# A change to a kernel

A Trainium2 kernel in Tile. Each change is traced through the code before it is run; then its result is given, and at the end why.

## The inputs

From the reference program:

~~~python
kernel_name = 'mk_hybrid_d1_jaxref_r4_5c62de'
~~~

The reference program's inputs, by name, type and shape:

~~~text
L0_attn_a_x: float32 [4, 512, 512]
L0_attn_a_gamma: float32 [512]
L0_attn_a_beta: float32 [512]
L0_attn_a_W1: float32 [128, 512]
L0_attn_a_b1: float32 [128]
L0_attn_a_W2: float32 [64, 128]
L0_attn_a_b2: float32 [64]
L0_attn_a_W3: float32 [1, 64]
L0_attn_a_b3: float32 [1]
L0_attn_a_Wqkv: float32 [192, 512]
L0_attn_a_bqkv: float32 [192]
L0_attn_a_Wout: float32 [512, 64]
L0_attn_a_bout: float32 [512]
L0_attn_b_W_attn: float32 [512, 1536]
L0_attn_b_W_proj: float32 [512, 512]
L0_attn_b_lambda_q1: float32 [512]
L0_attn_b_lambda_k1: float32 [512]
L0_attn_b_lambda_q2: float32 [512]
L0_attn_b_lambda_k2: float32 [512]
L0_ffn_w_gate_up: float32 [4096, 512]
L0_ffn_w_down: float32 [512, 2048]
~~~

## The kernel

This version passes the check below.

~~~python
import heapq
from contextlib import ExitStack
import numpy as np
import concourse.bass as bass
import concourse.tile as tile
from concourse import mybir
from concourse._compat import with_exitstack
from concourse.masks import make_identity
F32 = mybir.dt.float32
F16 = mybir.dt.float16
I32 = mybir.dt.int32
U32 = mybir.dt.uint32
AF = mybir.ActivationFunctionType
ALU = mybir.AluOpType
AX = mybir.AxisListType
PSUM = bass.MemoryType.PSUM
DRAM = bass.MemoryType.DRAM
B, S, D = 4, 512, 512
NT = S // 128
KK = D // 128
INTER = 2048
NC = INTER // 128
TOPK = 51
ROUNDS = (TOPK + 7) // 8
GROUPS = (13, 13, 13, 12)
EPS = 1e-5
ACT_ROWS = ((1,), (), (), ())
R_BUFS = 6
LEAD = 6
SX = 2.0 ** 10
PK_G, PK_B, PK_B1, PK_B2, PK_W3, PK_B3, PK_M1, PK_M2, PK_N = 0, 4, 8, 9, 10, 11, 12, 13, 14
def _size(dt):
    return 2 if dt == F16 else 4
class Plan:
    STICK = 8.0
    DRAIN = 0.1
    PERIOD = 3.41333
    LAG = {"PE": 0.2, "ACT": 0.135, "DVE": 0.12, "POOL": 0.06, "SP": 0.1}
    class Engine:
        def __init__(self, plan, key, eng):
            self.plan, self.key, self.eng = plan, key, eng
        def __getattr__(self, op):
            return lambda *a, **k: self.plan.add(self.key, self.eng, op, a, k)
    def __init__(self, nc):
        self.tasks, self.tiles, self.tags = [], {}, {}
        E = mybir.EngineType
        self.kinds = {"PE": E.PE, "ACT": E.Activation, "DVE": E.DVE, "POOL": E.Pool, "SP": E.SP}
        engs = (("PE", nc.tensor), ("ACT", nc.scalar), ("DVE", nc.vector), ("POOL", nc.gpsimd), ("SP", nc.sync))
        self.engines = [self.Engine(self, k, e) for k, e in engs]
    @staticmethod
    def free(ap):
        n = 1
        for d in list(ap.shape)[1:]:
            n *= d
        return n
    def cost(self, key, op, a, k):
        free = self.free
        if key == "PE":
            n, m = free(a[0]), free(a[1])
            f32 = a[1].dtype == F32
            if op == "transpose":
                return n / 1200 + 0.0025, 128, 0
            w = 32 if m <= 32 else 64 if m <= 64 else 128
            t = (n / 1200 + 0.0027) * 2 if f32 else n / 2400 + 0.0027
            if w < 128:
                t += 0.024 if f32 else 0.012
            return t, w, (a[0].start_partition() or 0) // w if w < 128 else 0
        if key == "SP":
            return 0.48, 0, 0
        aps = [x for x in a if hasattr(x, "tensor")]
        n = max(free(x) for x in aps)
        ptrs = sum(free(x) == 1 for x in list(a[1:]) + list(k.values()) if hasattr(x, "tensor"))
        psum = any(x.space == PSUM for x in aps)
        if key == "ACT":
            if op == "copy":
                t = 0.04 if psum else 0.08 + (0.29 if n > 600 else 0)
            elif "accum_out" in k:
                t = 0.33 if psum or n < 100 else 0.187
            else:
                t = (0.16 if psum else 0.185) + (0.04 if ptrs >= 2 else 0.0 if ptrs else -0.09)
            t += n / 1200
        elif key == "DVE":
            fast = op in ("tensor_scalar", "tensor_copy") and not psum
            if op == "reciprocal":
                t = 0.055 + n * 0.0064
            elif op in ("max_index", "match_replace"):
                t = 0.673
            elif op == "bn_aggr":
                t = 0.095
            elif op == "tensor_reduce" and not psum and list(a[1].ap)[-1][0] != 1:
                t = 0.06 + n * 0.00173
            elif fast and n == 1:
                t = 0.125 if ptrs >= 2 else 0.065
            else:
                t = 0.07 + n / (1920 if fast else 960)
                t += 0.06 * (ptrs if fast else op == "scalar_tensor_tensor" and ptrs > 0)
        elif op == "memset":
            t = 0.07 + n / 1200
        else:
            t = {"indirect_dma_start": 1.25, "affine_select": 0.4, "partition_all_reduce": 0.5, "tensor_tensor": 0.3 + 0.2 * n}[op]
        return t, 0, 0
    @staticmethod
    def span(ap):
        item = _size(ap.dtype)
        dims = list(ap.ap)
        lo = ap.offset
        if ap.space == DRAM:
            return 0, 1, lo * item, (lo + sum(s * (n - 1) for s, n in dims) + 1) * item
        p0 = ap.start_partition()
        lo -= p0 * dims[0][0] if lo >= dims[0][0] and dims[0][0] else 0
        return p0, p0 + ap.shape[0], lo * item, (lo + sum(s * (n - 1) for s, n in dims[1:]) + 1) * item
    def add(self, key, eng, op, a, k):
        i = len(self.tasks)
        deps, tiles = set(), []
        outs = [a[0]] + ([k["accum_out"]] if "accum_out" in k else [])
        ins = [x for x in list(a[1:]) + [v for n, v in k.items() if n != "accum_out"]]
        ins = [x.ap if isinstance(x, bass.IndirectOffsetOnAxis) else x for x in ins]
        for write, group in ((False, ins), (True, outs)):
            for x in group:
                if not hasattr(x, "tensor"):
                    continue
                name = x.tensor.name
                t = self.tiles.get(name)
                if t is None:
                    tag = getattr(x.tensor, "cap_key", None)
                    if tag is not None:
                        bufs = x.tensor.bufs or x.tensor.tag_meta.bufs
                        self.tags.setdefault(tag, [bufs, []])[1].append(name)
                    t = self.tiles[name] = {"tag": tag, "hist": [], "tasks": set()}
                tiles.append(name)
                r = self.span(x)
                keep = []
                for h in t["hist"]:
                    (p0, p1, b0, b1), j, w = h
                    hit = p0 < r[1] and r[0] < p1 and b0 < r[3] and r[2] < b1
                    if hit and (w or write):
                        if j != i:
                            deps.add(j)
                        if write and r[0] <= p0 and p1 <= r[1] and r[2] <= b0 and b1 <= r[3]:
                            continue
                    keep.append(h)
                keep.append((r, i, write))
                t["hist"] = keep
                t["tasks"].add(i)
        cost, width, col = self.cost(key, op, a, k)
        self.tasks.append((key, eng, op, a, k, deps, set(tiles), cost, width, col))
    def run(self, rank, edges, pre, tags, back=False, stick=0.0):
        tasks = self.tasks
        n = len(tasks)
        tags = {k: (b, list(reversed(t))) for k, (b, t) in tags.items()}
        left = {m: len(t["tasks"]) for m, t in self.tiles.items()}
        tagged = {m: t["tag"] for m, t in self.tiles.items()}
        waits = [pre[i] + sum(tagged[m] is not None for m in t[6]) for i, t in enumerate(tasks)]
        ready = [0.0] * n
        start = [0.0] * n
        freed = {m: 0.0 for m in self.tiles}
        now = {k: 0.0 for k in self.kinds}
        queue = 0.0
        able = {k: [] for k in self.kinds if k != "PE"}
        wide = {128: [], 64: [], 32: []}
        soon = {k: [] for k in self.kinds}
        for i in range(n):
            if not waits[i]:
                heapq.heappush(soon[tasks[i][0]], (0.0, i))
        order = []
        mode, cols, alle = 128, {}, 0.0
        win, busy, upto, slow = 0, 0.0, 0.0, False
        P = self.PERIOD
        def settle(i, t):
            if t > ready[i]:
                ready[i] = t
            waits[i] -= 1
            if not waits[i]:
                heapq.heappush(soon[tasks[i][0]], (ready[i], i))
        def place(tag, t):
            if tags[tag][1]:
                for j in self.tiles[tags[tag][1].pop()]["tasks"]:
                    settle(j, t)
        for tag, (bufs, _) in tags.items():
            for _ in range(bufs):
                place(tag, 0.0)
        while len(order) < n:
            best = None
            for k in self.kinds:
                if k == "PE" and (wide[128] or wide[64] or wide[32]) or k != "PE" and able[k]:
                    t = now[k]
                elif soon[k]:
                    t = max(now[k], soon[k][0][0])
                else:
                    continue
                if best is None or t < best[0]:
                    best = (t, k)
            t, k = best
            while soon[k] and soon[k][0][0] <= t:
                i = heapq.heappop(soon[k])[1]
                heapq.heappush(wide[tasks[i][8]] if k == "PE" else able[k], (rank[i], i))
            if k == "PE":
                w = min((h[0][0] - (stick if m == mode else 0.0), m) for m, h in wide.items() if h)[1]
                i = heapq.heappop(wide[w])[1]
                cost, _, col = tasks[i][7:]
                if back:
                    cost *= w / 128
                    end = now[k] = t + cost
                else:
                    if w != mode:
                        t = max(t, alle + self.DRAIN)
                        mode, cols = w, {}
                    t = max(t, cols.get(col, 0.0))
                    while win < int(t / P):
                        slow = busy < 0.58 * P or slow and busy < 0.75 * P
                        win += 1
                        busy = max(0.0, min(upto, (win + 1) * P) - win * P)
                    end = cols[col] = t + cost * (2 if slow else 1)
                    lo, hi = max(t, upto), end + 0.16
                    if hi > upto:
                        busy += max(0.0, min(hi, (win + 1) * P) - lo)
                        upto = hi
                    alle = max(alle, end)
                    now[k] = end if w == 128 else t + 0.0035
            else:
                i = heapq.heappop(able[k])[1]
                end = now[k] = t + tasks[i][7]
                if self.xfer[i] and not back:
                    queue = max(queue, t + 1.35) + self.xfer[i]
                    end = max(queue, t + 1.6 + self.xfer[i])
            order.append(i)
            start[i] = t
            for j, lag in edges[i]:
                settle(j, end + lag)
            for m in tasks[i][6]:
                freed[m] = max(freed[m], end)
                left[m] -= 1
                if not left[m] and tagged[m] is not None:
                    place(tagged[m], freed[m] + 0.2)
        return order, start, max(max(now.values()), alle)
    def issue(self, tc, rounds=5):
        tasks = self.tasks
        n = len(tasks)
        after, before = [[] for _ in range(n)], [[] for _ in range(n)]
        npre, nsuc = [0] * n, [0] * n
        self.xfer = [0.0] * n
        for i, t in enumerate(tasks):
            if t[2] == "dma_start":
                self.xfer[i] = self.free(t[3][0]) * t[3][0].shape[0] * _size(t[3][0].dtype) / 300e3
        for j, t in enumerate(tasks):
            for i in t[5]:
                k, kj = tasks[i][0], t[0]
                lag = 0.0 if k == kj == "PE" else self.LAG[k] + (0.05 if kj in ("PE", "POOL") else 0.0)
                if tasks[i][2] == "indirect_dma_start":
                    lag = 1.5
                after[i].append((j, lag))
                before[j].append((i, lag + (1.6 + self.xfer[i] if self.xfer[i] else 0.0)))
                npre[j] += 1
                nsuc[i] += 1
        rank, t = [], 0.0
        for task in tasks:
            rank.append(t)
            if task[0] == "PE":
                t += task[7] * task[8] / 128
        best = None
        for r in range(rounds + 1):
            key = {m: min(rank[i] for i in t["tasks"]) for m, t in self.tiles.items()}
            tags = {k: (b, sorted(ms, key=key.get) if r else ms) for k, (b, ms) in self.tags.items()}
            order, start, length = self.run(rank, after, npre, tags, stick=self.STICK)
            if best is None or length < best[0]:
                best = (length, order)
            if r == rounds:
                break
            end = [start[i] + tasks[i][7] for i in range(n)]
            key = {m: max(end[i] for i in t["tasks"]) for m, t in self.tiles.items()}
            tags = {k: (b, sorted(ms, key=key.get, reverse=True)) for k, (b, ms) in self.tags.items()}
            _, bs, _ = self.run([-e for e in end], before, nsuc, tags, True)
            rank = [-(bs[i] + tasks[i][7]) for i in range(n)]
        order = best[1]
        with tc.manual_schedule(engines=set(self.kinds.values())):
            for i in order:
                _, eng, op, a, k = tasks[i][:5]
                getattr(eng, op)(*a, **k)
@with_exitstack
def hybrid_block(ctx: ExitStack, tc: tile.TileContext, I, out):
    nc = tc.nc
    plan = Plan(nc)
    T, A, V, P, SP = plan.engines
    ps = ctx.enter_context(tc.tile_pool(name="ps", bufs=3, space=PSUM))
    dram = ctx.enter_context(tc.tile_pool(name="dram", bufs=1, space=DRAM))
    cpool = ctx.enter_context(tc.tile_pool(name="const", bufs=1))
    pp = ctx.enter_context(tc.tile_pool(name="pairs", bufs=2))
    fp = ctx.enter_context(tc.tile_pool(name="ffn", bufs=2))
    def const(name, shape, dt=F32, pool=None):
        return (pool or cpool).tile(shape, dt, name=name, tag=name)
    def zt(name):
        return ps.tile([128, 512], F32, name=name, tag="z", bufs=7)
    def pzt(name):
        return ps.tile([128, 512], F32, name=name, tag="z", bufs=7)
    def simt(name):
        return ps.tile([128, 512], F32, name=name, tag="sim", bufs=1)
    def acct(name):
        return ps.tile([128, 512], F32, name=name, tag="z", bufs=7)
    def wtmp(name):
        return fp.tile([128, 512], F32, name=name, tag="pt", bufs=5)
    def mm(o, l, r, st, sp):
        T.matmul(o, l, r, start=st, stop=sp)
    ident = const("ident", [128, 128])
    make_identity(nc, ident)
    ones = const("ones", [128, 128])
    P.memset(ones, 1.0)
    ebase = const("ebase", [128, 2])
    P.memset(ebase, float(np.float32(np.e)))
    sel = const("sel", [64, NT, 128], F16)
    SP.dma_start(sel, I["sel"])
    pk = const("pk", [128, PK_N])
    SP.dma_start(pk, I["pk"])
    ab1 = const("ab1", [128, 1])
    wout = const("wout", [65, D])
    SP.dma_start(wout, I["wout"])
    w2t = const("w2t", [128, 64])
    SP.dma_start(w2t, I["w2t"])
    xa_d = [dram.tile([128, NT, D], F32, name=f"xa{b}", tag=f"xa{b}") for b in range(B)]
    kv_d = [dram.tile([S, 128], F32, name=f"kv{b}", tag=f"kv{b}") for b in range(B)]
    wf_d = [dram.tile([128, 2, 1536], F16, name=f"wf{c}", tag=f"wf{c}") for c in range(NC)]
    wx_d = [dram.tile([128, 2, 2, 512], F16, name=f"wx{c}", tag=f"wx{c}") for c in range(8)]
    pw = const("pw", [128, 5])
    ipw = const("ipw", [128, 5])
    sc = const("sc", [128, 16])
    s_gu, s_d, s_a, s_p, s_w = (sc[:, i : i + 1] for i in range(5))
    c_tanh, c_down, c_exp, c_proj, c_kv, w_up, w_dn, c_nexp = (sc[:, i : i + 1] for i in range(5, 13))
    w2s = const("w2s", [128, 2, 64], F16)
    w2f = const("w2f", [128, 64])
    def top(dst, src, n):
        w = fp.tile([128, 4, 128], F32, name="diag", tag="ft", bufs=2)
        z = zt("top")
        for i in range(n):
            V.tensor_scalar(w[:, i, :], ident, src[:, i : i + 1], None, ALU.mult)
        mm(z[:, 0 : n * 128], ones, w[:, 0:n, :], True, True)
        V.tensor_reduce(dst, z[:, 0 : n * 128].rearrange("p (a n) -> p a n", n=128), AX.X, ALU.max)
    def pow2(dst, src, n):
        top(dst, src, n)
        d = dst.bitcast(I32)
        V.tensor_scalar(dst, dst, 1e-36, None, ALU.max)
        V.tensor_scalar(d, d, 0x7F800000, 1, ALU.bitwise_and, ALU.logical_shift_right)
        V.tensor_scalar(d, d, 127 << 22, None, ALU.add)
        V.tensor_scalar(d, d, 0x7F800000, None, ALU.bitwise_and)
    def rsqrt(y, x, u):
        yi = y.bitcast(I32)
        V.tensor_scalar(yi, x.bitcast(I32), 1, None, ALU.logical_shift_right)
        V.tensor_scalar(yi, yi, -1, 0x5F3759DF, ALU.mult, ALU.add)
        for _ in range(4):
            V.tensor_tensor(u, y, y, ALU.mult)
            V.scalar_tensor_tensor(u, u, -0.5, x, ALU.mult, ALU.mult)
            V.scalar_tensor_tensor(y, u, 1.5, y, ALU.add, ALU.mult)
    def prep_w2():
        b1 = pk[:, PK_B1 : PK_B1 + 1]
        V.scalar_tensor_tensor(ab1, b1, -1.0, b1, ALU.mult, ALU.max)
        j2 = fp.tile([128, 64], F32, name="j2", tag="ft", bufs=2)
        n1 = const("n1", [128, 1], pool=fp)
        A.activation(j2, w2t, AF.Square, accum_out=n1)
        pow2(pw[:, 4:5], n1, 1)
        V.reciprocal(ipw[:, 4:5], pw[:, 4:5])
        V.tensor_scalar(s_w, ipw[:, 4:5], 2.0 ** 12, None, ALU.mult)
        V.tensor_scalar(w_up, ipw[:, 4:5], 2.0 ** 26, None, ALU.mult)
        V.tensor_scalar(w_dn, pw[:, 4:5], 2.0 ** -26, None, ALU.mult)
        wn = fp.tile([128, 64], F32, name="w2n", tag="ft", bufs=2)
        V.tensor_scalar(wn, w2t, s_w, -1.0, ALU.mult, ALU.mult)
        V.tensor_copy(w2s[:, 0, :], wn)
        V.tensor_tensor(w2s[:, 1, :], wn, w2s[:, 0, :], ALU.subtract)
        V.tensor_scalar(w2f, w2t, s_w, None, ALU.mult)
    def prep_scales():
        n2 = const("n2", [128, 68], pool=fp)
        loads = [I["wgu"][t * 128 : (t + 1) * 128] for t in range(32)]
        loads += [I["wdn"][t * 128 : (t + 1) * 128, q * 512 : (q + 1) * 512] for t in range(4) for q in range(4)]
        loads += [I["wat"][t * 128 : (t + 1) * 128] for t in range(12)]
        loads += [I["wpr"][t * 128 : (t + 1) * 128] for t in range(4)]
        for i, src in enumerate(loads):
            w = wtmp(f"wn{i}")
            SP.dma_start(w, src)
            A.activation(w, w, AF.Square, accum_out=n2[:, i : i + 1])
            yield 0.5
        V.tensor_reduce(n2[:, 64:68], n2[:, 32:48].rearrange("p (t q) -> p t q", q=4), AX.X, ALU.add)
        nm = const("nm4", [128, 4], pool=fp)
        for k, (lo, hi) in enumerate(((0, 32), (64, 68), (48, 60), (60, 64))):
            V.tensor_reduce(nm[:, k : k + 1], n2[:, lo:hi], AX.X, ALU.max)
        pow2(pw[:, 0:4], nm, 4)
        V.reciprocal(ipw[:, 0:4], pw[:, 0:4])
        for k, e in enumerate((9, 12, 9, 12)):
            V.tensor_scalar(sc[:, k : k + 1], ipw[:, k : k + 1], 2.0 ** e, None, ALU.mult)
        p = [pw[:, i : i + 1] for i in range(4)]
        V.tensor_scalar(c_tanh, p[0], 2.0 ** -20, None, ALU.mult)
        V.tensor_scalar(c_down, p[0], p[0], 2.0 ** -16, ALU.mult, ALU.mult)
        V.tensor_scalar(c_down, c_down, p[1], None, ALU.mult)
        V.tensor_scalar(c_proj, p[2], p[3], 2.0 ** -21, ALU.mult, ALU.mult)
        V.tensor_scalar(c_proj, c_proj, 0.8, None, ALU.mult)
    def prep_lambda():
        yield 0
        dt_ = fp.tile([128, 2], F32, name="ldot", tag="ldot", bufs=1)
        for i in range(2):
            lv = [wtmp(f"lam{i}_{j}") for j in range(2)]
            for j in range(2):
                k = 2 * j + i
                SP.dma_start(lv[j], I["lam"][:, k * D : (k + 1) * D].to_broadcast([128, D]))
            V.tensor_tensor(lv[0], lv[0], lv[1], ALU.mult)
            V.tensor_reduce(dt_[:, i : i + 1], lv[0], AX.X, ALU.add)
        ev = fp.tile([128, 2], F32, name="lexp", tag="lexp", bufs=1)
        P.tensor_tensor(ev, ebase, dt_, ALU.pow)
        lm = fp.tile([128, 4], F32, name="lmv", tag="lmv", bufs=1)
        lam, nlam, mx, ic = (lm[:, i : i + 1] for i in range(4))
        V.tensor_tensor(lam, ev[:, 0:1], ev[:, 1:2], ALU.subtract)
        V.tensor_scalar(lam, lam, 0.2, None, ALU.add)
        V.tensor_scalar(nlam, lam, -1.0, None, ALU.mult)
        V.tensor_tensor(mx, lam, nlam, ALU.max)
        V.tensor_scalar(mx, mx, 1.0, None, ALU.max)
        V.tensor_scalar(mx.bitcast(I32), mx.bitcast(I32), 0x7F800000, None, ALU.bitwise_and)
        V.reciprocal(ic, mx)
        V.scalar_tensor_tensor(c_kv, pk[:, PK_M2 : PK_M2 + 1], nlam, pk[:, PK_M1 : PK_M1 + 1], ALU.mult, ALU.add)
        V.tensor_scalar(c_kv, c_kv, ic, 2.0 ** -16, ALU.mult, ALU.mult)
        V.tensor_scalar(c_exp, pw[:, 2:3], pw[:, 2:3], 2.0 ** -11, ALU.mult, ALU.mult)
        V.tensor_scalar(c_exp, c_exp, mx, None, ALU.mult)
        V.tensor_scalar(c_nexp, c_exp, -1.0, None, ALU.mult)
    def split(name, hi, lo, src, s):
        w = fp.tile([128, 512], F32, name=name, tag="pt", bufs=5)
        SP.dma_start(w, src)
        A.activation(hi, w, AF.Copy, scale=s)
        V.scalar_tensor_tensor(lo, w, s, hi, ALU.mult, ALU.subtract)
    def layernorm(name, src, dst, tiles):
        n, t0 = len(tiles), tiles[0]
        st = fp.tile([128, n, 6], F32, name=name + "st", tag="lnst", bufs=2)
        mv = fp.tile([128, n, 2], F32, name=name + "mv", tag="lnmv", bufs=2)
        rs = fp.tile([128, 4, n], F32, name=name + "rs", tag="lnrs", bufs=2)
        for i, t in enumerate(tiles):
            V.bn_stats(st[:, i, :], src[:, t, :])
        for i in range(n):
            V.bn_aggr(mv[:, i, :], st[:, i, :])
        V.tensor_scalar(rs[:, 0, :], mv[:, :, 1], EPS, SX ** -2.0, ALU.add, ALU.mult)
        rsqrt(rs[:, 1, :], rs[:, 0, :], rs[:, 3, :])
        V.scalar_tensor_tensor(rs[:, 2, :], mv[:, :, 0], -1.0, rs[:, 1, :], ALU.mult, ALU.mult)
        for i, t in enumerate(tiles):
            A.activation(dst[:, t, :], src[:, t, :], AF.Identity, scale=rs[:, 1, i : i + 1], bias=rs[:, 2, i : i + 1])
    st_a = {}
    def phase_a(b):
        x = bigt(f"x{b}")
        if b == 0:
            for t in range(NT):
                SP.dma_start(x[:, t], I["x"][b, t * 128 : (t + 1) * 128])
        else:
            SP.dma_start(x, I["x"][b].rearrange("(t p) d -> p t d", p=128))
        wa = bigt(f"wa{b}", (128, 1472))
        SP.dma_start(wa, I["wa"])
        w1t = wa[:, 0:512].rearrange("p (k n) -> p k n", k=KK)
        wqkv = wa[:, 512:1280].rearrange("p (k n) -> p k n", k=KK)
        bqkv = wa[:, 1280:1472]
        xl = bigt(f"xl{b}")
        xa = bigt(f"xs{b}")
        st = fp.tile([128, NT, 6], F32, name=f"ln0_{b}st", tag="lnst", bufs=2)
        mv = fp.tile([128, NT, 2], F32, name=f"ln0_{b}mv", tag="lnmv", bufs=2)
        rs = fp.tile([128, 8, NT], F32, name=f"ln0_{b}rs", tag="lnrs", bufs=2)
        n = 2 if b == 0 else NT
        for t0 in range(0, NT, n):
            ts = range(t0, t0 + n)
            a, c, r1, r, nb, na = (rs[:, i, t0 : t0 + n] for i in range(6))
            for t in ts:
                V.bn_stats(st[:, t, :], x[:, t, :])
                V.bn_aggr(mv[:, t, :], st[:, t, :])
            mean, var = mv[:, t0 : t0 + n, 0], mv[:, t0 : t0 + n, 1]
            V.tensor_scalar(a, var, EPS, None, ALU.add)
            V.scalar_tensor_tensor(c, a, EPS, var, ALU.mult, ALU.add)
            rsqrt(rs[:, 2:4, t0 : t0 + n], rs[:, 0:2, t0 : t0 + n], rs[:, 6:8, t0 : t0 + n])
            V.scalar_tensor_tensor(nb, mean, -1.0, r, ALU.mult, ALU.mult)
            for t in ts:
                if b == 0 and t % 2:
                    V.tensor_scalar(xl[:, t, :], x[:, t, :], mv[:, t, 0:1], rs[:, 3, t : t + 1], ALU.subtract, ALU.mult)
                else:
                    A.activation(xl[:, t, :], x[:, t, :], AF.Identity, scale=rs[:, 3, t : t + 1], bias=rs[:, 4, t : t + 1])
            yield 0
            V.scalar_tensor_tensor(na, mean, -1.0, r1, ALU.mult, ALU.mult)
            V.tensor_scalar(r1, r1, 1.0, None, ALU.add)
            for t in ts:
                V.tensor_scalar(xa[:, t, :], x[:, t, :], rs[:, 2, t : t + 1], rs[:, 5, t : t + 1], ALU.mult, ALU.add)
            yield 0
        SP.dma_start(xa_d[b], xa)
        xn = bigt(f"xnT{b}", (128, KK, S))
        for k in range(KK):
            tp = zt(f"xt{b}_{k}")
            for t in range(NT):
                T.transpose(tp[:, t * 128 : (t + 1) * 128], xl[:, t, k * 128 : (k + 1) * 128], ident)
            gk, bk = pk[:, PK_G + k : PK_G + k + 1], pk[:, PK_B + k : PK_B + k + 1]
            if b == 0 and k % 2:
                V.tensor_scalar(xn[:, k, :], tp, gk, bk, ALU.mult, ALU.add)
            else:
                A.activation(xn[:, k, :], tp, AF.Identity, scale=gk, bias=bk)
            yield 1
        hp = zt(f"hp{b}")
        for k in range(KK):
            mm(hp, w1t[:, k, :], xn[:, k, :], k == 0, k == KK - 1)
        m1 = pp.tile([128, 8], F32, name=f"hm{b}", tag="hm", bufs=3)
        V.tensor_reduce(m1[:, 0:1], hp, AX.X, ALU.max, apply_absolute_value=True)
        V.tensor_tensor(m1[:, 0:1], m1[:, 0:1], ab1, ALU.add)
        top(m1[:, 1:2], m1[:, 0:1], 1)
        V.tensor_scalar(m1[:, 1:2], m1[:, 1:2], 1e-18, None, ALU.max)
        V.tensor_scalar(m1[:, 1:2].bitcast(I32), m1[:, 1:2].bitcast(I32), 0x7F800000, None, ALU.bitwise_and)
        V.reciprocal(m1[:, 2:3], m1[:, 1:2])
        V.tensor_scalar(m1[:, 3:4], m1[:, 2:3], 2.0 ** 14, None, ALU.mult)
        V.tensor_scalar(m1[:, 4:5], m1[:, 2:3], w_up, pk[:, PK_B2 : PK_B2 + 1], ALU.mult, ALU.mult)
        V.tensor_scalar(m1[:, 5:6], m1[:, 1:2], w_dn, pk[:, PK_W3 : PK_W3 + 1], ALU.mult, ALU.mult)
        V.tensor_scalar(m1[:, 6:7], m1[:, 3:4], pk[:, PK_B1 : PK_B1 + 1], None, ALU.mult)
        tr = bigt(f"ht{b}", (128, 2, S))
        hc = pp.tile([128, 2, S], F32, name=f"h32{b}", tag="hw", bufs=4)
        A.activation(hc[:, 0, :], hp, AF.Copy, scale=m1[:, 3:4])
        A.activation(hc[:, 1, :], hp, AF.Identity, scale=m1[:, 3:4], bias=m1[:, 6:7])
        V.tensor_scalar(tr.bitcast(I32), hc.bitcast(I32), -8192, None, ALU.bitwise_and)
        hw = pp.tile([128, 2, S], F32, name=f"hw{b}", tag="hw", bufs=4)
        hv = hw.bitcast(F16).rearrange("p a (n t) -> p a n t", t=2)
        A.copy(hv[:, :, :, 1], tr)
        V.tensor_tensor(hv[:, :, :, 0], hc, tr, ALU.subtract)
        yield 4
        zp = zt(f"zp{b}")
        av = hw[:, 1, :].bitcast(F16).rearrange("p (g s k t) -> p g s k t", s=2, k=16, t=2)
        for n, (w, t) in enumerate(((0, 0), (1, 1), (0, 1))):
            for s in range(2):
                mm(zp[64 * s : 64 * s + 64, 0:256], w2s[:, w, :], av[:, :, s, :, t], n == 0, n == 2)
        zb = pp.tile([128, 256], F32, name=f"zb{b}", tag="zb", bufs=2)
        V.tensor_scalar(zb, zp[:, 0:256], -1.0, m1[:, 4:5], ALU.mult, ALU.add)
        w3 = pp.tile([128, 47], F32, name=f"w3{b}", tag="w3", bufs=3)
        P.memset(w3, 0.0)
        V.tensor_copy(w3[0:64, 15:16], m1[0:64, 5:6])
        V.tensor_copy(w3[64:128, 31:32], m1[64:128, 5:6])
        q = pp.tile([128, NT, 64], F32, name=f"q{b}", tag="q", bufs=3)
        kv = fp.tile([128, NT, 128], F32, name=f"kvs{b}", tag="pt", bufs=5)
        for t in range(NT):
            qp = zt(f"qp{b}_{t}")
            for k in range(KK):
                mm(qp[:, 0:192], xn[:, k, t * 128 : (t + 1) * 128], wqkv[:, k, :], k == 0, k == KK - 1)
            V.tensor_tensor(q[:, t, :], qp[:, 0:64], bqkv[:, 0:64], ALU.add)
            V.tensor_tensor(kv[:, t, :], qp[:, 64:192], bqkv[:, 64:192], ALU.add)
            yield 1
        SP.dma_start(kv_d[b].rearrange("(t p) e -> p t e", p=128), kv)
        st_a[b] = (hw, zb, w3, q, hc, m1)
    sims = {}
    row = [0]
    topks = []
    def pair_group(b, it, k, g):
        hw, zb, _, _, h32, m1 = st_a[b]
        i1 = it * 128 + g * 32 + k
        m = pp.tile([128, 2, S], F32, name=f"m{b}_{i1}", tag="m", bufs=3)
        z = acct(f"z{b}_{i1}") if b == 0 and g % 2 else pzt(f"z{b}_{i1}")
        r = pp.tile([128, S], F32, name=f"r{b}_{i1}", tag="r", bufs=R_BUFS)
        if g in ACT_ROWS[b]:
            for s in range(2):
                i = i1 + 16 * s
                A.activation(m[:, s, :], h32[:, 0, :], AF.Relu, scale=-1.0, bias=h32[:, 1, i : i + 1])
                mm(z[64 * s : 64 * s + 64, :], w2f, m[:, s, :], True, True)
            bias = m1[:, 4:5]
        else:
            V.tensor_scalar(m[:, 0, :], hw[:, 0, :], hw[:, 1, i1 : i1 + 1], None, ALU.min)
            V.tensor_scalar(m[:, 1, :], hw[:, 0, :], hw[:, 1, i1 + 16 : i1 + 17], None, ALU.min)
            mv = m.bitcast(F16).rearrange("p a (n t) -> p a n t", t=2)
            for n, (w, t) in enumerate(((0, 0), (1, 1), (0, 1))):
                for s in range(2):
                    mm(z[64 * s : 64 * s + 64, :], w2s[:, w, :], mv[:, s, :, t], n == 0, n == 2)
            c = it * 64 + g * 16 + k
            bias = zb[:, c : c + 1]
        A.activation(r, z, AF.Relu, bias=bias)
        return r
    sims_open = {}
    def pair_sums(b, it, k, rr):
        w3 = st_a[b][2]
        if k == 0:
            sims_open[0] = simt(f"sim{b}_{it}")
        sim = sims_open[0]
        for g in range(4):
            mm(sim[32 * g : 32 * g + 32, :], w3[:, 15 - k : 47 - k], rr[g], k == 0, k == 15)
        if k < 15:
            return
        s = pp.tile([128, S], F32, name=f"sims{b}_{it}", tag="sims", bufs=2)
        A.activation(s, sim, AF.Identity, bias=pk[:, PK_B3 : PK_B3 + 1])
        dg = s[:, it * 128 : (it + 1) * 128]
        P.affine_select(dg, dg, [[-1, 128]], ALU.not_equal, 0.0, base=0, channel_multiplier=1)
        sims[b, it] = s
        topks.append([topk_tile(b, it), row[0], b])
    aos = {}
    def topk_tile(b, it):
        s = sims.pop((b, it))
        idx = pp.tile([128, 8 * ROUNDS], U32, name=f"idx{b}_{it}", tag="idx")
        vm = pp.tile([128, 8 * ROUNDS], F32, name=f"vm{b}_{it}", tag="vm")
        for r in range(ROUNDS):
            sl = slice(8 * r, 8 * r + 8)
            V.max(vm[:, sl], s)
            V.max_index(idx[:, sl], vm[:, sl], s)
            if r + 1 < ROUNDS:
                V.match_replace(s, vm[:, sl], s, -3.0e38)
            yield 0.7
        q = st_a[b][3][:, it, :]
        sc_ = pp.tile([128, TOPK, 32], F32, name=f"sc{b}_{it}", tag="sc", bufs=1)
        gs = []
        lo = 0
        for gi, n in enumerate(GROUPS):
            g = pp.tile([128, 13, 128], F32, name=f"g{b}_{it}_{gi}", tag="g", bufs=5)
            for j in range(n):
                P.indirect_dma_start(
                    g[:, j, :], None, kv_d[b], bass.IndirectOffsetOnAxis(ap=idx[:, lo + j : lo + j + 1], axis=0))
            V.tensor_tensor(g[:, :n, 0:64], g[:, :n, 0:64], q.unsqueeze(1).to_broadcast([128, n, 64]), ALU.mult)
            V.tensor_tensor(sc_[:, lo : lo + n, :], g[:, :n, 0:32], g[:, :n, 32:64], ALU.add)
            gs.append((g, lo, n))
            lo += n
            yield 3
        mx = pp.tile([128, 2, 32], F32, name=f"mx{b}_{it}", tag="mx")
        c = float(1.0 / np.sqrt(2.0))
        V.tensor_reduce(mx[:, 0, :], sc_.rearrange("p n h -> p h n"), AX.X, ALU.max)
        V.tensor_scalar(mx[:, 0, :], mx[:, 0, :], -c, None, ALU.mult)
        for h in range(32):
            A.activation(sc_[:, :, h], sc_[:, :, h], AF.Exp, scale=c, bias=mx[:, 0, h : h + 1], accum_out=mx[:, 1, h : h + 1])
            if h % 4 == 3:
                yield 1
        V.reciprocal(mx[:, 1, :], mx[:, 1, :])
        pa = pp.tile([128, 4, 64], F32, name=f"pa{b}_{it}", tag="pa", bufs=1)
        for gi, (g, lo, n) in enumerate(gs):
            pv = g[:, :n, 64:128]
            V.tensor_tensor(
                pv.rearrange("p n (d h) -> p n d h", d=2),
                pv.rearrange("p n (d h) -> p n d h", d=2),
                sc_[:, lo : lo + n, :].unsqueeze(2).to_broadcast([128, n, 2, 32]), ALU.mult)
            V.tensor_reduce(pa[:, gi, :], pv.rearrange("p n c -> p c n"), AX.X, ALU.add)
            yield 1
        ao = pp.tile([128, 64], F32, name=f"ao{b}_{it}", tag="ao", bufs=8)
        V.tensor_reduce(ao, pa.rearrange("p g c -> p c g"), AX.X, ALU.add)
        V.tensor_tensor(
            ao.rearrange("p (d h) -> p d h", d=2), ao.rearrange("p (d h) -> p d h", d=2),
            mx[:, 1, :].unsqueeze(1).to_broadcast([128, 2, 32]), ALU.mult)
        aos[b, it] = ao
    def bigt(name, shape=(128, NT, D), dt=F32):
        return fp.tile(list(shape), dt, name=name, tag="big", bufs=5)
    def out_a(b):
        X = fp.tile([128, NT, D], F32, name=f"X{b}", tag="X", bufs=2)
        SP.dma_start(X, xa_d[b])
        for it in range(NT):
            tp = zt(f"aop{b}_{it}")
            T.transpose(tp[0:64, 0:128], aos.pop((b, it)), ident)
            at = fp.tile([65, 128], F32, name=f"at{b}_{it}", tag="hl", bufs=2)
            P.memset(at[64:65, :], 1.0)
            A.copy(at[0:64, :], tp[0:64, 0:128])
            yield 0.4
            op = zt(f"op{b}_{it}")
            mm(op, at, wout, True, True)
            V.tensor_tensor(X[:, it, :], op, X[:, it, :], ALU.add)
            yield 0.9
        return X
    def normed_t(name, X, zt=zt):
        xh = bigt(name + "xh")
        xt = bigt(name + "xt", (128, 2, KK, S), F16)
        for hf in range(2):
            tiles = range(2 * hf, 2 * hf + 2)
            layernorm(f"{name}{hf}", X, xh, tiles)
            yield 5
            for t in tiles:
                tp = zt(f"{name}t{t}")
                for k in range(KK):
                    T.transpose(tp[:, k * 128 : (k + 1) * 128], xh[:, t, k * 128 : (k + 1) * 128], ident)
                tv = tp.rearrange("p (k n) -> p k n", k=KK)
                cs = slice(t * 128, (t + 1) * 128)
                A.copy(xt[:, 0, :, cs], tv)
                V.tensor_tensor(xt[:, 1, :, cs], tv, xt[:, 0, :, cs], ALU.subtract)
                yield 0.5
        return xt
    PARTS = ((0, 0), (0, 1), (1, 0))
    def ffn(name, X, first=False):
        xt = yield from normed_t(name, X)
        H = S // 2
        def down(acc, h, w, c):
            for n, (i, j) in enumerate(PARTS):
                for t in range(2):
                    mm(acc[t], h[:, i, t * 128 : (t + 1) * 128], w[:, j, :], c == 0 and n == 0, c == NC - 1 and n == 2)
                yield 0.43
        def load_wd(nm, c):
            w = fp.tile([128, 2, 512], F16, name=f"{name}{nm}{c}", tag="wd", bufs=3)
            SP.dma_start(w, wf_d[c][:, :, 1024:1536])
            return w
        def add(acc, t0):
            for t in range(2):
                V.scalar_tensor_tensor(X[:, t0 + t, :], acc[t], c_down, X[:, t0 + t, :], ALU.mult, ALU.add)
        hk = fp.tile([128, NC, 2, H], F16, name=f"{name}hk", tag="hk", bufs=1)
        acc = [acct(f"{name}a{t}") for t in range(2)]
        for c in range(NC):
            w = fp.tile([128, 2, 2, KK, 128], F16, name=f"{name}w{c}", tag="wgu", bufs=2)
            wr = w.rearrange("p h g k m -> p h (g k m)")
            if first:
                wd = fp.tile([128, 2, 512], F16, name=f"{name}wd{c}", tag="wd", bufs=3)
                for q in range(3):
                    cs = slice(q * 512, q * 512 + 512)
                    o = wd if q == 2 else wr[:, :, cs]
                    split(f"{name}wr{c}_{q}", o[:, 0], o[:, 1], I["wf"][c, :, cs], s_d if q == 2 else s_gu)
                SP.dma_start(wf_d[c][:, :, 0:1024], wr)
                SP.dma_start(wf_d[c][:, :, 1024:1536], wd)
            else:
                SP.dma_start(wr, wf_d[c][:, :, 0:1024])
                wd = load_wd("wd", c)
            gu = []
            for g in range(2):
                z = zt(f"{name}z{c}_{g}")
                n = 0
                for (i, j) in PARTS:
                    for k in range(KK):
                        mm(z, w[:, i, g, k, :], xt[:, j, k, :], n == 0, n == 11)
                        n += 1
                    yield 0.86
                gu.append(z)
            t = fp.tile([128, S], F32, name=f"{name}t{c}", tag="ft", bufs=2)
            A.activation(t, gu[0], AF.Tanh, scale=c_tanh)
            V.scalar_tensor_tensor(t, t, 1.0, gu[0], ALU.add, ALU.mult)
            V.scalar_tensor_tensor(t, gu[1], 2.0 ** -35, t, ALU.mult, ALU.mult)
            ha = fp.tile([128, 2, H], F16, name=f"{name}h{c}", tag="fh", bufs=3)
            for h, ts_ in ((ha, slice(0, H)), (hk[:, c], slice(H, S))):
                A.copy(h[:, 0, :], t[:, ts_])
                V.tensor_tensor(h[:, 1, :], t[:, ts_], h[:, 0, :], ALU.subtract)
            if c:
                yield from down(acc, *last)
            last = (ha, wd, c)
        yield from down(acc, *last)
        add(acc, 0)
        acc = [acct(f"{name}b{t}") for t in range(2)]
        for c in range(NC):
            yield from down(acc, hk[:, c], load_wd("we", c), c)
        add(acc, 2)
    def serial(*gens):
        for g in gens:
            yield from g()
    def attn_b(name, X, first=False, late=False):
        z_ = pzt if late else zt
        s_cost = 0.8 if late else 1.2
        PT, ppool, ptag = (R_BUFS, pp, "r") if late else (5, fp, "pt")
        xt = yield from normed_t(name, X, z_)
        def load_wx(w, c, s):
            if first:
                for j in range(2):
                    split(f"{name}wr{c}_{j}", w[:, 0, j], w[:, 1, j], I["wx"][:, 2 * c + j, :], s)
                SP.dma_start(wx_d[c], w)
            else:
                SP.dma_start(w, wx_d[c])
        qk_d = []
        for g in range(4):
            w = fp.tile([128, 2, 2, KK, 128], F16, name=f"{name}wq{g}", tag="wgu", bufs=2)
            load_wx(w.rearrange("p h j k m -> p h j (k m)"), g, s_a)
            qk_d.append(dram.tile([2, 2, 128, S], F16, name=f"{name}qkd{g}", tag="qkd", bufs=8))
            for a in range(2):
                z = z_(f"{name}qk{g}_{a}")
                n = 0
                for (i, j) in PARTS:
                    for k in range(KK):
                        mm(z, w[:, i, a, k, :], xt[:, j, k, :], n == 0, n == 11)
                        n += 1
                hl = fp.tile([128, 2, S], F16, name=f"{name}hl{g}_{a}", tag="hl", bufs=2)
                cs = 2.0 ** -13 if a == 0 else c_kv
                A.activation(hl[:, 0, :], z, AF.Copy, scale=cs)
                V.scalar_tensor_tensor(hl[:, 1, :], z, cs, hl[:, 0, :], ALU.mult, ALU.subtract)
                SP.dma_start(qk_d[g][a].rearrange("h p n -> p h n"), hl)
                yield 2.6
        def load2(nm, c, s):
            w = bigt(name + nm, (128, 2, 2, 2, 512), F16)
            for kp in range(2):
                load_wx(w[:, kp], c + kp, s)
            return w
        def rows(z, l, w, t):
            n = 0
            for (i, j) in PARTS:
                for k in range(KK):
                    mm(z, l[:, i, k, t * 128 : (t + 1) * 128], w[:, k // 2, j, k % 2, :], n == 0, n == 11)
                    n += 1
        v = bigt(name + "v", (128, NT, D))
        ws = load2("wv", 4, s_a)
        for t in range(NT):
            z = z_(f"{name}v{t}")
            rows(z, xt, ws, t)
            A.copy(v[:, t, :], z)
            yield 2.6
        def stack(g):
            if late:
                qs = pp.tile([98, 4, S], F16, name=f"{name}qs{g}", tag="m", bufs=3)
                ks = pp.tile([98, 4, S], F16, name=f"{name}ks{g}", tag="hw", bufs=4)
            else:
                qks = bigt(f"{name}qks{g}", (98, 2, 4, S), F16)
                qs, ks = qks[:, 0], qks[:, 1]
            for dst, a, order in ((qs, 0, (0, 0, 1)), (ks, 1, (0, 1, 0))):
                for r, part in enumerate(order):
                    SP.dma_start(dst[32 * r : 32 * r + 32], qk_d[g][a, part].rearrange("(h r) n -> r h n", h=4))
            P.memset(ks[96:98], 2.0 ** 11)
            nm = fp.tile([128, 3, 4, 4], F32, name=f"{name}nm{g}", tag="nm", bufs=2)
            for h in range(4):
                for t in range(NT):
                    z = z_(f"{name}s{g}_{h}_{t}")
                    mm(z, qs[0:96, h, t * 128 : (t + 1) * 128], ks[0:96, h, :], True, True)
                    V.tensor_reduce(nm[:, 0, h, t : t + 1], z, AX.X, ALU.max)
                    if True:
                        V.tensor_scalar(nm[:, 2, h, t : t + 1], nm[:, 0, h, t : t + 1], c_nexp, None, ALU.mult)
                        A.activation(z, z, AF.Exp, scale=c_exp, bias=nm[:, 2, h, t : t + 1], accum_out=nm[:, 1, h, t : t + 1])
                    yield s_cost
            yield 1.5
            n = 32
            ms = fp.tile([128, 2 * n], F32, name=f"{name}ms{g}", tag="ms", bufs=2)
            mh = fp.tile([128, n], F16, name=f"{name}mh{g}", tag="mh", bufs=2)
            nf = nm.rearrange("p a h t -> p (a h t)")
            V.tensor_scalar(nf[:, 0:16], nf[:, 0:16], -(2.0 ** -11), None, ALU.mult)
            V.tensor_scalar(nf[:, 16:32], nf[:, 16:32], 2.0 ** -9, None, ALU.mult)
            V.reciprocal(nf[:, 16:32], nf[:, 16:32])
            V.tensor_copy(mh, nf[:, 0:n])
            V.tensor_copy(ms[:, 0:n], mh)
            V.tensor_tensor(ms[:, n : 2 * n], nf[:, 0:n], mh, ALU.subtract)
            zm = z_(f"{name}mt{g}")
            T.transpose(zm[0 : 2 * n, 0:128], ms, ident)
            mr = fp.tile([2 * n, 128], F16, name=f"{name}mr{g}", tag="mr", bufs=2)
            A.copy(mr, zm[0 : 2 * n, 0:128])
            for part in range(2):
                SP.dma_start(qs[96 + part : 97 + part].rearrange("o h (t n) -> o (h t) n", n=128), mr[n * part : n * part + 16, :])
            stacks.append((qs, ks, mr))
        stacks = []
        pre = serial(*(lambda g=g: stack(g) for g in range(4)))
        for _ in range(4 * LEAD):
            yield next(pre)
        at = bigt(name + "ao", (128, 2, KK, S), F16)
        def products(o, st, pt, l):
            for h in range(4):
                mm(o[32 * h : 32 * h + 32, :], l(h), pt[h], st == 0, st == NT - 1)
            return 0.85
        def finish(st, pt, av, g):
            yield products(av, st, pt, lambda h: v[:, st, (4 * g + h) * 32 : (4 * g + h + 1) * 32])
        for g in range(4):
            qs, ks, mr = stacks[g]
            av = (simt if late else acct)(f"{name}av{g}")
            last = None
            for st in range(NT):
                pt = [ppool.tile([128, S], F32, name=f"{name}pt{g}_{st}_{h}", tag=ptag, bufs=PT) for h in range(4)]
                for h in range(4):
                    z = z_(f"{name}st{g}_{st}_{h}")
                    mm(z, ks[:, h, st * 128 : (st + 1) * 128], qs[:, h, :], True, True)
                    A.activation(pt[h], z, AF.Exp, scale=c_exp)
                    yield s_cost
                    yield next(pre, 0)
                    if last and h == PT - 5:
                        yield from finish(*last)
                last = (st, pt, av, g)
            yield from finish(*last)
            rl = fp.tile([128, S], F32, name=f"{name}rl{g}", tag="ft", bufs=2)
            z = z_(f"{name}rb{g}")
            for t in range(NT):
                mm(z[:, t * 128 : (t + 1) * 128], sel[:, t, :], mr, True, True)
            A.activation(rl, z, AF.Copy, scale=2.0 ** -19)
            V.tensor_tensor(rl, av, rl, ALU.mult)
            A.copy(at[:, 0, g, :], rl)
            V.tensor_tensor(at[:, 1, g, :], rl, at[:, 0, g, :], ALU.subtract)
            yield 0
        ws = load2("wp", 6, s_p)
        for t in range(NT):
            z = z_(f"{name}p{t}")
            rows(z, at, ws, t)
            V.scalar_tensor_tensor(X[:, t, :], z, c_proj, X[:, t, :], ALU.mult, ALU.add)
            yield 2.6
    def weave(*parts):
        at = [p[2] for p in parts]
        live = set(range(len(parts)))
        while live:
            i = min(live, key=lambda j: (at[j], j))
            c = next(parts[i][0], None)
            if c is None:
                live.discard(i)
            else:
                at[i] += c / parts[i][1]
                yield c
    def emit(gen):
        for _ in gen:
            pass
    def step_topks(flush=-1):
        for t in list(topks):
            while t[2] <= flush or t[1] <= row[0]:
                c = next(t[0], None)
                if c is None:
                    topks.remove(t)
                    break
                t[1] += c
    def pairs(b):
        last = None
        for it in range(NT):
            for k in range(16):
                row[0] += 1
                step_topks()
                rr = []
                for g in range(4):
                    rr.append(pair_group(b, it, k, g))
                    yield 0.85 if g in ACT_ROWS[b] else 0.65
                    if g == 0 and last:
                        pair_sums(*last)
                        yield 0.86
                last = (b, it, k, rr)
        pair_sums(*last)
        yield 0.86
        if b == B - 1:
            step_topks(b)
    def store(b):
        SP.dma_start(out[b].rearrange("(t p) d -> p t d", p=128), X.pop(b))
    X = {}
    def start(b):
        step_topks(b)
        X[b] = yield from out_a(b)
    def f1(b, **kw):
        return lambda: ffn(f"f{b}", X[b], **kw)
    def at(b, **kw):
        return lambda: attn_b(f"b{b}", X[b], **kw)
    def f2(b):
        def g():
            yield from ffn(f"e{b}", X[b])
            store(b)
        return g
    prep_w2()
    emit(phase_a(0))
    emit(weave((pairs(0), 1, 0), (serial(lambda: phase_a(1), prep_scales, prep_lambda), 0.3, 0)))
    main = serial(lambda: pairs(1), lambda: pairs(2), lambda: pairs(3))
    side = serial(
        lambda: start(0),
        lambda: weave((f1(0, first=True)(), 1, 0), (phase_a(2), 0.2, 20)),
        at(0, first=True),
        lambda: weave((f2(0)(), 1, 0), (phase_a(3), 0.2, 20)),
        lambda: start(1), f1(1), at(1), f2(1), lambda: start(2), f1(2))
    emit(weave((main, 1, 0), (side, 1.8, 100)))
    emit(start(3))
    emit(weave((at(2, late=True)(), 1, 0), (f1(3)(), 1, 20)))
    emit(weave((serial(at(3, late=True), f2(3)), 1, 0), (f2(2)(), 1, 20)))
    plan.issue(tc)
def _layouts(v):
    f = {k[3:]: np.ascontiguousarray(np.asarray(a)) for k, a in v.items()}
    perm = np.array([2 * h + d for d in range(2) for h in range(32)])
    wqkv = f["attn_a_Wqkv"].reshape(3, 64, D)[:, perm].reshape(192, D)
    bqkv = f["attn_a_bqkv"].reshape(3, 64)[:, perm].reshape(1, 192)
    kt = lambda w: w.T.reshape(KK, 128, -1).transpose(1, 0, 2)
    m1 = np.tile(np.repeat(np.array([1.0, 0.0], np.float32), 16), 4)[:, None]
    pk = np.concatenate(
        [f["attn_a_gamma"].reshape(KK, 128).T, f["attn_a_beta"].reshape(KK, 128).T, f["attn_a_b1"][:, None],
         np.tile(f["attn_a_b2"], 2)[:, None], np.tile(f["attn_a_W3"][0], 2)[:, None],
         np.broadcast_to(f["attn_a_b3"], (128, 1)), m1, 1.0 - m1], axis=1)
    wa = np.concatenate([kt(f["attn_a_W1"]).reshape(128, -1), kt(wqkv).reshape(128, -1), np.broadcast_to(bqkv, (128, 192))], axis=1)
    sel = np.zeros((2, 32, NT, 4, 32), np.float16)
    for h in range(4):
        for t in range(NT):
            sel[:, 16 + 4 * h + t, t, h] = 1.0
    sel = sel.reshape(64, NT, 128)
    wgu, wdn = f["ffn_w_gate_up"], f["ffn_w_down"]
    g = wgu.reshape(2, NC, 128, KK, 128).transpose(1, 4, 0, 3, 2).reshape(NC, 128, 1024)
    d = wdn.T.reshape(NC, 128, D)
    wat, wpr = f["attn_b_W_attn"], f["attn_b_W_proj"]
    c = np.arange(256).reshape(4, 4, 16)
    cols = []
    for t in range(4):
        for o in (0, 256):
            cols.append(np.concatenate([np.concatenate([c[t, h] + o, c[t, h] + o + 512]) for h in range(4)]))
    wx = [wat[:, i].reshape(KK, 128, 128).transpose(1, 0, 2).reshape(128, 512) for i in cols]
    wx += [wat[k * 128 : (k + 1) * 128, 1024:] for k in range(KK)]
    wx += [wpr[k * 128 : (k + 1) * 128] for k in range(KK)]
    lam = np.concatenate([f["attn_b_lambda_" + n] for n in ("q1", "q2", "k1", "k2")])[None]
    r = {
        "x": f["attn_a_x"], "pk": pk, "wa": wa, "sel": sel,
        "wout": np.concatenate([f["attn_a_Wout"][:, perm].T, f["attn_a_bout"][None]]), "w2t": f["attn_a_W2"].T,
        "wgu": wgu, "wdn": wdn, "wat": wat.T, "wpr": wpr, "wf": np.concatenate([g, d], axis=2),
        "wx": np.stack(wx, axis=1), "lam": lam,
    }
    return {k: np.ascontiguousarray(a) for k, a in r.items()}
def kernel(**inputs):
    import concourse.bacc as bacc
    from concourse.bass_utils import run_bass_kernel_spmd
    arrays = _layouts(inputs)
    nc = bacc.Bacc("TRN2", target_bir_lowering=False, num_devices=1)
    I = {k: nc.dram_tensor(k, a.shape, mybir.dt.from_np(a.dtype), kind="ExternalInput").ap() for k, a in arrays.items()}
    out = nc.dram_tensor("out", (B, S, D), F32, kind="ExternalOutput").ap()
    with tile.TileContext(nc, schedule_with_timeline_sim=True) as tc:
        hybrid_block(tc, I, out)
    r = run_bass_kernel_spmd(nc, [arrays], core_ids=[0])
    return r.results[0]["out"]
~~~

## The check

Each version is built for the chip and then run in the instruction-level simulator with its race detector on. The run must end, and the outputs must be finite and agree with the reference within bounds. A version can fail by a data race, a semaphore race, a deadlock, NaN or inf, wrong values, a read of memory that it has not written, or a refusal by the build. The simulator fills memory that was never written with NaN and refuses most reads of bytes that still belong to an earlier tile. Tile gives a tile its slot at its first write; tiles of one tag take their slots in the order in which the code first writes them, while other ready work may be reordered; a deadlock over slots is found when the kernel is built.

## Change 1, to the kernel above

~~~diff
--- before.py
+++ after.py
@@ -23,6 +23,7 @@
 TOPK = 51
 ROUNDS = (TOPK + 7) // 8
 GROUPS = (13, 13, 13, 12)
+PAUSE = 4.0
 EPS = 1e-5
 ACT_ROWS = ((1,), (), (), ())
 R_BUFS = 6
@@ -43,6 +44,8 @@
             return lambda *a, **k: self.plan.add(self.key, self.eng, op, a, k)
     def __init__(self, nc):
         self.tasks, self.tiles, self.tags = [], {}, {}
+        self.behind = ((), 0.0)
+        self.pause = {}
         E = mybir.EngineType
         self.kinds = {"PE": E.PE, "ACT": E.Activation, "DVE": E.DVE, "POOL": E.Pool, "SP": E.SP}
         engs = (("PE", nc.tensor), ("ACT", nc.scalar), ("DVE", nc.vector), ("POOL", nc.gpsimd), ("SP", nc.sync))
@@ -142,6 +145,10 @@
                 keep.append((r, i, write))
                 t["hist"] = keep
                 t["tasks"].add(i)
+        for j in self.behind[0]:
+            deps.add(j)
+            self.pause[j, i] = self.behind[1]
+        self.behind = ((), 0.0)
         cost, width, col = self.cost(key, op, a, k)
         self.tasks.append((key, eng, op, a, k, deps, set(tiles), cost, width, col))
     def run(self, rank, edges, pre, tags, back=False, stick=0.0):
@@ -248,6 +255,7 @@
                 lag = 0.0 if k == kj == "PE" else self.LAG[k] + (0.05 if kj in ("PE", "POOL") else 0.0)
                 if tasks[i][2] == "indirect_dma_start":
                     lag = 1.5
+                lag = self.pause.get((i, j), lag)
                 after[i].append((j, lag))
                 before[j].append((i, lag + (1.6 + self.xfer[i] if self.xfer[i] else 0.0)))
                 npre[j] += 1
@@ -535,6 +543,7 @@
         st_a[b] = (hw, zb, w3, q, hc, m1)
     sims = {}
     row = [0]
+    gathered = []
     topks = []
     def pair_group(b, it, k, g):
         hw, zb, _, _, h32, m1 = st_a[b]
@@ -580,27 +589,31 @@
         s = sims.pop((b, it))
         idx = pp.tile([128, 8 * ROUNDS], U32, name=f"idx{b}_{it}", tag="idx")
         vm = pp.tile([128, 8 * ROUNDS], F32, name=f"vm{b}_{it}", tag="vm")
+        q = st_a[b][3][:, it, :]
+        sc_ = pp.tile([128, TOPK, 32], F32, name=f"sc{b}_{it}", tag="sc", bufs=1)
+        gs = []
         for r in range(ROUNDS):
             sl = slice(8 * r, 8 * r + 8)
             V.max(vm[:, sl], s)
+            plan.behind = (tuple(gathered), PAUSE)
             V.max_index(idx[:, sl], vm[:, sl], s)
             if r + 1 < ROUNDS:
                 V.match_replace(s, vm[:, sl], s, -3.0e38)
-            yield 0.7
-        q = st_a[b][3][:, it, :]
-        sc_ = pp.tile([128, TOPK, 32], F32, name=f"sc{b}_{it}", tag="sc", bufs=1)
-        gs = []
-        lo = 0
-        for gi, n in enumerate(GROUPS):
-            g = pp.tile([128, 13, 128], F32, name=f"g{b}_{it}_{gi}", tag="g", bufs=5)
-            for j in range(n):
+            done = 0
+            for col in range(8 * r, min(8 * r + 8, TOPK)):
+                if not gs or j == GROUPS[len(gs) - 1]:
+                    g, j = pp.tile([128, 13, 128], F32, name=f"g{b}_{it}_{len(gs)}", tag="g", bufs=5), 0
+                    gs.append((g, col, GROUPS[len(gs)]))
                 P.indirect_dma_start(
-                    g[:, j, :], None, kv_d[b], bass.IndirectOffsetOnAxis(ap=idx[:, lo + j : lo + j + 1], axis=0))
-            V.tensor_tensor(g[:, :n, 0:64], g[:, :n, 0:64], q.unsqueeze(1).to_broadcast([128, n, 64]), ALU.mult)
-            V.tensor_tensor(sc_[:, lo : lo + n, :], g[:, :n, 0:32], g[:, :n, 32:64], ALU.add)
-            gs.append((g, lo, n))
-            lo += n
-            yield 3
+                    g[:, j, :], None, kv_d[b], bass.IndirectOffsetOnAxis(ap=idx[:, col : col + 1], axis=0))
+                j += 1
+                done += j == GROUPS[len(gs) - 1]
+            gathered[:] = range(len(plan.tasks) - min(8, TOPK - 8 * r), len(plan.tasks))
+            yield 2
+            if done:
+                w, lo, n = gs[-1 if j == GROUPS[len(gs) - 1] else -2]
+                V.tensor_tensor(w[:, :n, 0:64], w[:, :n, 0:64], q.unsqueeze(1).to_broadcast([128, n, 64]), ALU.mult)
+                V.tensor_tensor(sc_[:, lo : lo + n, :], w[:, :n, 0:32], w[:, :n, 32:64], ALU.add)
         mx = pp.tile([128, 2, 32], F32, name=f"mx{b}_{it}", tag="mx")
         c = float(1.0 / np.sqrt(2.0))
         V.tensor_reduce(mx[:, 0, :], sc_.rearrange("p n h -> p h n"), AX.X, ALU.max)
~~~

### Trace

1. The diff, hunk by hunk.
 - `PAUSE = 4.0`: a constant.
 - `Plan.__init__`: adds `self.behind` and `self.pause`, Python state only.
 - `Plan.add`: the indices in `behind[0]` join `deps` of the next task; `pause[j, i]` is stored; `behind` is cleared.
 - `issue`: `lag` for such an edge becomes 4.0.
 - `gathered = []`: list shared by all top-k generators.
 - `topk_tile`: gathers move into the `max`/`max_index`/`match_replace` rounds, 8 columns per round. Score products come after `yield 2`. Tags touched: `g` (5 bufs), `sc` (1), `idx`, `vm` (2 each). No shape changes, and no PSUM.

2. Do the group indices come out right? `GROUPS` is 13, 13, 13, 12.
 - Round 0: cols 0–7. `not gs` short-circuits, so the unbound `j` is not read. `g, j = ..., 0` makes g0, and `GROUPS[len(gs)]` is evaluated before the append, giving 13. After the round `j` is 8 and `done` 0.
 - Round 1: cols 8–15. Col 12 makes `j` 13 and `done` 1. Col 13 opens g1 with `lo`=13; `j` ends at 3. `gs[-2]` is g0, which is complete.
 - Round 2: cols 16–23, `j` 11, `done` 0.
 - Round 3: col 25 completes g1, col 26 opens g2, and `gs[-2]` is g1.
 - Round 4: cols 32–39. Col 38 completes g2, col 39 opens g3 with n=12 and `j`=1; `gs[-2]` is g2.
 - Round 5: cols 40–47, `j` 9, none complete.
 - Round 6: `min(56, 51)` gives cols 48–50, `j`=12=`GROUPS[3]`, and `gs[-1]` is g3.
 
 Every group is handled once, with `lo` 0, 13, 26, 39. `sc_` rows 0–50 are all written before the `tensor_reduce` to `mx`. Row 12 of g3 is unwritten but every read is `[:, :n]` with n=12.

3. Does each gather read a written index? Gather `col` of round r reads `idx[:, col : col + 1]`, written by `V.max_index(idx[:, sl], ...)` in the same round. `Plan.add` unwraps `IndirectOffsetOnAxis` to its `ap` and records the read, so the edge exists in the plan, and Tile adds the semaphore. The next `max_index` writes columns 8r+8 onward, disjoint from those in flight. Were Tile's tracking coarser, it would add a wait, not remove one. `vm` and `s` are used by the same three instructions in the same order as before.

4. Does `gathered` name the gathers? `range(len(plan.tasks) - min(8, TOPK - 8 * r), len(plan.tasks))`: rounds 0–5 give 8, round 6 gives `51-48`=3. Between `match_replace` and that line only `P.indirect_dma_start` adds tasks, exactly 8 or 3. So the indices are gathers. `behind` is set after `V.max` was added and directly before `max_index`, whose `add` consumes it. On the first round of the first top-k it is an empty tuple.

5. Can these edges form a cycle? Each `j` is an index already in `tasks`, so `j < i`. `deps` is a set, so `npre` and `after` count an edge once. `pause.get((i, j), lag)` uses (producer, consumer) in `issue`, matching `self.pause[j, i]` in `add`, where j is the producer. If an edge is also a data edge, its lag alone changes. The plan's lag is a timing model; real ordering remains Tile's.

6. Can slots deadlock, now that rounds wait on `g` slots? A top-k appended at row R emits its rounds at about R+1 through R+12 (cost 14), then 8 yields of 1 for exps and 4 for the products: 26 in total. The next is appended at R+16, so two overlap, and a third never does.
 The next one's g0 takes the fifth slot. Its g1, first written in its round 1, waits for the earlier top-k's g0, freed by the `pa` reduction. Its `sc_` likewise waits for the single `sc` slot.
 Does that `pa` work wait for the later top-k? It needs its own `g`, `sc`, `mx`, `pa`, `ao`; the `behind` edges go only onto `max_index`, and the earlier generator has issued all seven of its own before the later starts. So the wait runs one way.

7. A longer chain: `sims` has 2 bufs, so the similarity tile of it+2 waits for the rounds of it, and these now wait for the `pa` work of it−1. The similarity tile of it+2 is emitted near R+32; the rounds are emitted by R+12 and the earlier `pa` by about R+10. That `pa` needs no `z`, `r` or `sim` slot. `ao` has 8 slots; the ninth, for batch 2, waits for `out_a(0)`, emitted during `pairs(1)`. The similarity tile and the ninth `ao` wait for work emitted before them, so PSUM `z` slots are likely not held in a ring.

8. Do the reordering rounds of `issue` break the `g` order? For r≥1, tags are sorted by ranks from the backward run. The next top-k's first gather follows its `max_index`, which follows the previous top-k's last gathers through `behind`; thus every `g` of one top-k ranks before those of the next. Reversed, five slots hold four tiles of the later plus one of the earlier, which suffices. `run` places a tile only after the evicted tile's last task is in `order`, so a completed order can be issued serially.

9. Flushes: `step_topks(flush)` takes generators in list order, so `gathered` never interleaves two generators' rounds. `start(b)` still flushes before `aos.pop`. `q = st_a[b][3][:, it, :]` is now taken earlier, yet `phase_a(b)` finished before `pairs(b)`. `kv_d[b]` is stored in `phase_a(b)`, recorded as a DRAM write, and precedes the gathers in the plan.

10. Legality: the instructions, dtypes and operands are the old ones; `g[:, j, :]` with j at most 12 is in bounds. The gathers stay on GpSimd, where the Trainium skill puts indirect DMA. GpSimd descriptor generation may stall behind VectorE port use, costing time only. SBUF totals are unchanged.

11. Weighing: no fault found. The riskiest new access is the score product on `w` while the next group is being gathered; `gs[-1 if j == GROUPS[len(gs) - 1] else -2]` selects the finished group on each trip. The remaining doubt is a slot stall in the planner, which steps 6–8 argue against. The forecast is that the version passes.

Verdict before the run: it passes the check (chance of passing: 88 in 100).

### Result

The version passed the check. It also gave the right result on a Trainium2 chip.

## Why change 1 passed

A near version read memory that it had not written, or went out of bounds:

~~~text
RuntimeError: Attempt to read data for sbuf tensor g0_0_1_419 (id: 223) accessed memory that's partially uninitialized
~~~

From that version to this one:

~~~diff
--- before.py
+++ after.py
@@ -24,5 +24,5 @@
 ROUNDS = (TOPK + 7) // 8
 GROUPS = (13, 13, 13, 12)
-PAUSE = 10.0
+PAUSE = 4.0
 EPS = 1e-5
 ACT_ROWS = ((1,), (), (), ())
@@ -45,5 +45,5 @@
     def __init__(self, nc):
         self.tasks, self.tiles, self.tags = [], {}, {}
-        self.behind = None
+        self.behind = ((), 0.0)
         self.pause = {}
         E = mybir.EngineType
@@ -146,8 +146,8 @@
                 t["hist"] = keep
                 t["tasks"].add(i)
-        if self.behind:
-            deps.add(self.behind[0])
-            self.pause[self.behind[0], i] = self.behind[1]
-            self.behind = None
+        for j in self.behind[0]:
+            deps.add(j)
+            self.pause[j, i] = self.behind[1]
+        self.behind = ((), 0.0)
         cost, width, col = self.cost(key, op, a, k)
         self.tasks.append((key, eng, op, a, k, deps, set(tiles), cost, width, col))
@@ -596,5 +596,5 @@
             sl = slice(8 * r, 8 * r + 8)
             V.max(vm[:, sl], s)
-            plan.behind = (gathered[0], PAUSE) if gathered else None
+            plan.behind = (tuple(gathered), PAUSE)
             V.max_index(idx[:, sl], vm[:, sl], s)
             if r + 1 < ROUNDS:
@@ -609,10 +609,10 @@
                 j += 1
                 done += j == GROUPS[len(gs) - 1]
-            gathered[:] = [len(plan.tasks) - 1]
+            gathered[:] = range(len(plan.tasks) - min(8, TOPK - 8 * r), len(plan.tasks))
             yield 2
             if done:
-                g, lo, n = gs[-1 if j == GROUPS[len(gs) - 1] else -2]
-                V.tensor_tensor(g[:, :n, 0:64], g[:, :n, 0:64], q.unsqueeze(1).to_broadcast([128, n, 64]), ALU.mult)
-                V.tensor_tensor(sc_[:, lo : lo + n, :], g[:, :n, 0:32], g[:, :n, 32:64], ALU.add)
+                w, lo, n = gs[-1 if j == GROUPS[len(gs) - 1] else -2]
+                V.tensor_tensor(w[:, :n, 0:64], w[:, :n, 0:64], q.unsqueeze(1).to_broadcast([128, n, 64]), ALU.mult)
+                V.tensor_tensor(sc_[:, lo : lo + n, :], w[:, :n, 0:32], w[:, :n, 32:64], ALU.add)
         mx = pp.tile([128, 2, 32], F32, name=f"mx{b}_{it}", tag="mx")
         c = float(1.0 / np.sqrt(2.0))
~~~

The gathers now span rounds, so the Python name `g` must keep meaning the open group from one round to the next. Round 1 is the first place where that can break: column 12 completes g0, and columns 13 to 15 fill rows 0 to 2 of g1. The finished group is then picked by `gs[... else -2]`. This version binds it to `w`, so in round 2 `P.indirect_dma_start(g[:, j, :], ...)` still writes g1, at rows 3 to 10; columns 24 and 25 fill rows 11 and 12.

The near version wrote `g, lo, n = gs[...]`. That rebound `g` to g0 while `j` stayed at 3, so rounds 2 and 3 sent those ten gathers into g0. The product in round 3 then read `g[:, :n, 0:64]` of g1 with n=13 and rows 3 to 12 never written. The message names `g0_0_1`, group 1 of batch 0, tile 0, as partially uninitialized. It names no instruction, so that product as the reader is likely.

The rule is plain Python name binding in the code, plus the check's refusal to read unwritten bytes. The differing `PAUSE`, `behind` and `gathered` lines change planner edges and lags; they choose no gather's destination.

The trace in hindsight. The forecast was right. Step 2 decided it: its row counts hold only if `g` still names the open group at the next round. It never states that, and step 11 credits the selection index; the near version had the same index and failed, so the new name `w` is the closing line.

Step 1, "8 columns per round": round 6 gathers 3, as step 4 counts.

Step 9's "`phase_a(b)` finished before `pairs(b)`" rests, for batches 2 and 3, on weave costs not added up; `pair_group` already needs `st_a[b]` earlier than the moved read.

The result settles step 11's doubt about a slot stall for this build, and the chip gave the right result in its own run.

To carry over. When a loop body is split so that a tile stays open across trips, follow each Python name from the end of one trip into the next: unpacking a finished tile into the open tile's name redirects the later writes.
